# A change to a kernel

A Trainium2 kernel in raw Bass. Each change is traced through the code before it is run; then its result is given, and at the end why.

## The inputs

From the reference program:

~~~python
kernel_name = 'mk_gnn_preln_d1_gnn_r32_f8d3ec'
~~~

The reference program's inputs, by name, type and shape:

~~~text
x: float32 [50000, 128]
src: int32 [25000]
dst: int32 [25000]
L0_gnn_W1_0: float32 [256, 128]
L0_gnn_b1_0: float32 [128]
L0_gnn_W2_0: float32 [128, 128]
L0_gnn_b2_0: float32 [128]
L0_gnn_ln_g0: float32 [128]
L0_gnn_ln_b0: float32 [128]
L0_gnn_W1_1: float32 [256, 128]
L0_gnn_b1_1: float32 [128]
L0_gnn_W2_1: float32 [128, 128]
L0_gnn_b2_1: float32 [128]
L0_gnn_ln_g1: float32 [128]
L0_gnn_ln_b1: float32 [128]
~~~

## The kernel

This version passes the check below. Parts that the changes do not touch are left out, as marked.

~~~python
from contextlib import ExitStack
import concourse.bass as bass
from concourse import mybir
F32 = mybir.dt.float32
BF16 = mybir.dt.bfloat16
I32 = mybir.dt.int32
ALU = mybir.AluOpType
ACT = mybir.ActivationFunctionType
AX = mybir.AxisListType
P = 128
EPS = 1e-5
SLOPE = 0.01
HALO = 8
WIDE = P + 2 * HALO
K = 4
RX = 4
RM = 3
RB = 3
RW = 6
RO = 3
RC = 3
RH = 4
RP = 3
W = 96
PARTS = 3
HALF = P // 2
def build(nc, x, src, dst, weights, out):
    N, D = x.shape
    E = src.shape[0]
    NODE_TILES = -(-N // P)
    ROW = 2 * P
    PAIRS = -(-E // ROW)
    EDGE_TILES = 2 * PAIRS
    NPAD = -(-N // (4 * P)) * 4 * P
    SUM_TILES = NPAD // P + 1
    GROUPS = EDGE_TILES // K
    assert EDGE_TILES % K == 0
    COLS = K * P
    SLOTS = GROUPS * COLS
    SPAN = HALO + ROW + HALO
    NODE_GROUPS = NPAD // COLS
    assert NODE_GROUPS == 2 * GROUPS
    LINE = 16
    LINES = NODE_TILES // LINE + 1
    STARTS = LINES * LINE
    PB, CB = P.bit_length() - 1, LINE.bit_length() - 1
    AHEAD = 448
    LAST = N - P
    h_dram = [nc.dram_tensor(f"h{l}_rows", [NPAD, D], F32, kind="Internal").ap() for l in range(2)]
    sums_dram = nc.dram_tensor("sums_rows", [SUM_TILES * P, D], F32, kind="Internal").ap()
    dst_dram = nc.dram_tensor("dst_lines", [EDGE_TILES, WIDE], F32, kind="Internal").ap()
    count_dram = nc.dram_tensor("counts", [EDGE_TILES, PARTS, P], BF16, kind="Internal").ap()
    b_dram = nc.dram_tensor("b_rows", [SLOTS + P, D + 1], F32, kind="Internal").ap()
    part_dram = nc.dram_tensor("dst_parts", [2, EDGE_TILES, WIDE], BF16, kind="Internal").ap()
    starts_dram = nc.dram_tensor("starts", [STARTS], I32, kind="Internal").ap()
    with ExitStack() as ctx:
        def sb(name, shape, dt=F32):
            return ctx.enter_context(nc.sbuf_tensor(name, shape, dt))
        def sem(name):
            return ctx.enter_context(nc.semaphore(name))
        def per_layer(name):
            return [sem(f"{name}{l}") for l in range(2)]
        e_h1T = sb("e_h1T", [P, GROUPS, COLS])
        h1_flat = e_h1T[:, :, :].rearrange("p g c -> p (g c)")
        def over(g, shape):
            size = 1
            for n in shape[1:]:
                size *= n
            view = h1_flat[0:shape[0], g * COLS:g * COLS + size]
            names = "abc"[0:len(shape) - 1]
            sizes = {name: n for name, n in zip(names, shape[1:])}
            return view.rearrange(f"p ({' '.join(names)}) -> p {' '.join(names)}", **sizes)
        ident = sb("ident", [P, P])
# ... lines 74 to 98 left out
        LINE_OUT = 16 * (3 + PARTS)
# ... lines 100 to 112 left out
        ones_col = sb("ones_col", [P, 1])
        zero_row = sb("zero_row", [1, COLS], BF16)
        bias_rows = sb("bias_rows", [PARTS, 2, D], BF16)
        node_iota = sb("node_iota", [P, K, P])
        group_neg = sb("group_neg", [P, NODE_GROUPS])
        eps_col = sb("eps_col", [P, 1])
# ... lines 119 to 137 left out
        psum = [ctx.enter_context(nc.psum_tensor(f"psum{i}", [P, K, P], F32)) for i in range(8)]
# ... lines 139 to 153 left out
        MASKS = 9
        CONSTS = 11
        COLS_MADE = 2
# ... lines 157 to 170 left out
        earlier = over(15, [P, P])
# ... lines 172 to 179 left out
        g_root = sb("g_root", [P, 2])
        g_zero = h1_flat[:, 15 * COLS + P:15 * COLS + 2 * P]
        node_in = [sem(f"node_in{k}") for k in range(3)]
        node_vector = [sem(f"node_vector{k}") for k in range(3)]
# ... lines 184 to 190 left out
        NODE_V = [5, 7, 8]
        EDGE_V, EDGE_T = 13, 6
        e_x = sb("e_x", [P, RX, 2, K, D])
        e_n = sb("e_n", [P, 2, K, D])
        e_hT = sb("e_hT", [P, 2, COLS])
        e_hidT = sb("e_hidT", [P, COLS])
        z_rows = e_hidT[:, :].rearrange("p (k d) -> p k d", k=K)
        t_ring = [e_n[:, c, :, :] for c in range(2)] + [e_hT[:, c, :].rearrange("p (k d) -> p k d", k=K) for c in range(2)]
        RT = 4
        part_weights = sb("part_weights", [2, P], BF16)
        e_m = sb("e_m", [P, RM, K, D])
        e_count = sb("e_count", [K * PARTS, RC, COLS], BF16)
        b2_block = sb("b2_block", [K * PARTS, K, D], BF16)
        e_line = sb("e_line", [P, RB, K, WIDE])
        e_same = sb("e_same", [P, RM, K, WIDE])
        e_yT = sb("e_yT", [P, COLS])
        e_zs = sb("e_zs", [P, COLS])
        e_v = sb("e_v", [P, 2, COLS])
        e_yn = sb("e_yn", [P, K, D])
        e_rows = sb("e_rows", [P, RP, K, D + 1])
# ... lines 211 to 215 left out
        RQ = RX + RO + 1
# ... lines 217 to 235 left out
        parts_cut, parts_cast, parts_out, line_spread = sem("parts_cut"), sem("parts_cast"), sem("parts_out"), sem("line_spread")
# ... lines 237 to 252 left out
        b_h, b_z, b_m, b_e, b_f, b_p = psum[0], psum[1], psum[2], psum[5], psum[6], psum[7]
        b_y = (psum[3], psum[4])
        b_done = (b_e, b_f)
        def flat(bank):
            return bank[:, :, :].rearrange("p a b -> p (a b)")
        b_line = [flat(b)[:, 0:2 * WIDE] for b in (psum[1], psum[2])]
        def b_turn(g):
            return b_e if g < GROUPS - 2 else (b_m, b_h)[g - (GROUPS - 2)]
        def b_place(l, w):
            return b_z if l == 0 and w >= NODE_GROUPS - 6 and w % 2 else b_p
        def wait_apart(eng, semaphore, value):
            eng.wait_ge(semaphore, value)
            eng.sem_inc(waited, 1)
        def sp_general(sp):
            def node_step(k, base, n):
                table = x if k == 0 else sums_dram
                sp.dma_start(g_rows[:, 0, :], table[bass.ds(base, P), :]).then_inc(node_in[k], 16)
                if k == 2:
                    sp.dma_start(g_x[:, :], x[bass.ds(base, P), :]).then_inc(node_in[k], 16)
                wait_apart(sp, node_vector[k], NODE_V[k] * n + NODE_V[k])
                target = (h_dram[0], h_dram[1], out)[k]
                sp.dma_start(target[bass.ds(base, P), :], g_node[:, 4, :]).then_inc(node_out[k], 16)
                wait_apart(sp, node_out[k], 16 * n + 16)
# ... lines 276 to 303 left out
        def scalar_general(act):
            act.wait_ge(weights_made, 1)
            for k in range(3):
                with act.Fori(0, NODE_TILES) as n:
                    act.wait_ge(node_vector[k], NODE_V[k] * n + 2)
                    nc.scalar.activation(g_root[:, 0:1], g_mean[:, 1:2], ACT.Sqrt,
                                         bias=eps_col[:, 0:1]).then_inc(node_root[k], 1)
        def vector_general(dve):
            dve.wait_ge(blanks_made, 4)
            def node_steps(k, n, steps):
                def step(ins):
                    steps[0] += 1
                    ins.then_inc(node_vector[k], 1)
                    wait_apart(dve, node_vector[k], NODE_V[k] * n + steps[0])
                dve.wait_ge(node_in[k], (16 if k < 2 else 32) * n + (16 if k < 2 else 32))
                step(nc.vector.bn_stats(g_stats[:, :], g_rows[:, 0, :]))
                step(nc.vector.bn_aggr(g_mean[:, :], g_stats[:, :]))
# ... lines 321 to 330 left out
                step(nc.vector.tensor_tensor(g_node[:, 2, :], g_node[:, 1, :], vecs[:, k - 1, 3, :], ALU.add))
                last = g_node[:, 4, :] if k == 1 else g_node[:, 3, :]
                step(nc.vector.scalar_tensor_tensor(last, g_node[:, 2, :], SLOPE, g_node[:, 2, :], ALU.mult, ALU.max))
                if k == 2:
                    step(nc.vector.tensor_tensor(g_node[:, 4, :], g_node[:, 3, :], g_x[:, :], ALU.add))
            def edge_steps(l, t):
                count = [0]
                def step(ins):
                    count[0] += 1
                    ins.then_inc(edge_vector[l], 1)
                    wait_apart(dve, edge_vector[l], EDGE_V * t + count[0])
                dst_col = dst_cols[:, bass.ds(t, 1)]
                step(nc.vector.tensor_copy(g_key[:, :], dst_col.to_broadcast([P, P])))
# ... lines 344 to 363 left out
                step(nc.vector.tensor_tensor(g_msg[:, 1, :], psum[5][:, 0, :], g_rows[:, 2, :], ALU.add))
                assert count[0] == EDGE_V
            for k in range(3):
                if k:
# ... lines 368 to 373 left out
        def tensor_general(pe):
            for l in range(2):
                with pe.Fori(0, EDGE_TILES) as t:
                    def after(dve_steps):
                        pe.wait_ge(edge_vector[l], EDGE_V * t + dve_steps)
                    after(1)
                    nc.tensor.transpose(psum[0][:, 0, :], g_key[:, :], ident[:, :]).then_inc(edge_tensor[l], 1)
                    pe.wait_ge(edge_in[l], 48 * t + 48)
                    for c in range(2):
                        last = nc.tensor.transpose(psum[1][:, c, :], g_rows[:, c, :], ident[:, :])
                    last.then_inc(edge_tensor[l], 1)
                    after(8)
                    nc.tensor.matmul(psum[2][:, 0, :], g_hT[:, 0, :], w1d[l][:, :], start=True, stop=False)
                    nc.tensor.matmul(psum[2][:, 0, :], g_hT[:, 1, :], w1[l][:, 1, :], start=False,
                                     stop=True).then_inc(edge_tensor[l], 1)
                    after(10)
                    nc.tensor.transpose(psum[3][:, 0, :], g_hid[:, 1, :], ident[:, :]).then_inc(edge_tensor[l], 1)
                    after(11)
                    nc.tensor.matmul(psum[4][:, 0, :], g_hidT[:, :], w2[l][:, :], start=True,
                                     stop=True).then_inc(edge_tensor[l], 1)
                    after(12)
                    nc.tensor.matmul(psum[5][:, 0, :], g_same[:, 0, :], g_msg[:, 0, :], start=True,
                                     stop=True).then_inc(edge_tensor[l], 1)
        R0, R1 = 6, 4
        LINE_AHEAD = 0
        STEPS = (GROUPS + R0 + 4, GROUPS + R1 + 5)
        ACT_ROWS = GROUPS - 4
        ACT_WINDOWS = GROUPS - 2
        OWN_BANK = GROUPS - 2
        LATE = GROUPS + 2
        def active(g):
            return 0 <= g < GROUPS
        def uses(g, ring):
            return g // ring + 1
        def in_layer(l, g, ring, total):
            return uses(g, ring) + (len(range(g % ring, total, ring)) if l == 1 else 0)
        def need(eng, semaphore, count):
            if count > 0:
                eng.wait_ge(semaphore, count)
        def node_rows(table, first, blocks):
            return table[first:first + blocks * 2 * P, :].rearrange("(b p h) d -> p b (h d)", p=P, h=2)
        def node_tile(tile, blocks):
            return tile[:, 0:2 * blocks, :].rearrange("p (b h) d -> p b (h d)", h=2)
        def rest_of(first):
            blocks = (N - first) // (2 * P)
            return blocks, (N - first) % (2 * P) // 2
        def load_nodes(eng, to, w, signal):
            first = w * COLS
            if first + COLS <= N:
                eng.dma_start(node_tile(to, K // 2), node_rows(x, first, K // 2)).then_inc(signal, 16)
            else:
                blocks, rest = rest_of(first)
                eng.dma_start(node_tile(to, blocks), node_rows(x, first, blocks)).then_inc(signal, 16)
                eng.dma_start(to[0:rest, 2 * blocks:2 * blocks + 2, :],
                              x[N - 2 * rest:N, :].rearrange("(p h) d -> p h d", h=2)).then_inc(signal, 16)
        def loads_of(w):
            return 16 if w * COLS + COLS <= N else 32
        def store_nodes(eng, l, w):
            first = w * COLS
            if l == 0:
                eng.dma_start(h_dram[1][first:first + COLS, :].rearrange("(j p) d -> p j d", p=P),
                              w_out[:, w % RO, :, :]).then_inc(stored[0][w % RO], 16)
                return
            signal, rows = stored[1][w % RQ], x_ring[w % RQ]
            if first + COLS <= N:
                eng.dma_start(node_rows(out, first, K // 2), node_tile(rows, K // 2)).then_inc(signal, 16)
            else:
                blocks, rest = rest_of(first)
                eng.dma_start(node_rows(out, first, blocks), node_tile(rows, blocks)).then_inc(signal, 16)
                eng.dma_start(out[N - 2 * rest:N, :].rearrange("(p h) d -> p h d", h=2),
                              rows[0:rest, 2 * blocks:2 * blocks + 2, :]).then_inc(signal, 16)
        def all_stored(l, slot):
            ring = (RO, RQ)[l]
            return 16 * len(range(slot, NODE_GROUPS, ring)) + (16 if l == 1 and slot == (NODE_GROUPS - 1) % ring else 0)
        def line_parts(b):
            return e_line[0:2, b % RB, :, :].rearrange("p k c -> p (k c)").bitcast(BF16)[:, 0:K * WIDE]
        def windows(u):
            return range(2 * u, 2 * u + 2) if active(u) else ()
        def store_rows(eng, l, r):
            eng.wait_ge(rows_made[l], r + 1)
            eng.dma_start(b_dram[r * COLS:(r + 1) * COLS, :].rearrange("(k p) d -> p k d", p=P),
                          e_rows[:, r % RP, :, :]).then_inc(rows_out[r % RP], 16)
        def rows_landed(eng, l, u):
            last = min(u + 1, GROUPS - 1)
            for q in range(max(last - RP + 1, 0), last + 1):
                eng.wait_ge(rows_out[q % RP], 16 * in_layer(l, q, RP, GROUPS))
        def load_window(eng, starts, l, w):
            need(eng, placed[l], w - RW + 1)
            if l == 1 and w < RW:
                eng.wait_ge(placed[0], NODE_GROUPS)
            eng.load(starts, start_row[0:1, w * K:(w + 1) * K])
            for j in range(K):
                at = eng.snap(starts[j], min_val=0, max_val=E)
                eng.dma_start(w_win[0:W, w % RW, j, :], b_dram[bass.ds(at, W), :]).then_inc(win_in[w % RW], 16)
        def sp_fast(sp):
            starts = [sp.alloc_register(f"start_{j}") for j in range(K)]
            def load_windows(l, u):
                rows_landed(sp, l, u)
                for w in windows(u)[0:1 if l == 0 and u >= ACT_WINDOWS else 2]:
                    load_window(sp, starts, l, w)
            def load_line(l, b):
                need(sp, same_made[0] if l == 0 else line_spread, b - RB + 1)
                if l == 1 and b < RB:
                    sp.wait_ge(same_made[0], GROUPS)
                if l == 0:
                    sp.dma_start(e_line[:, b % RB, :, :].rearrange("p k c -> p (k c)"),
                                 dst_dram[b * K:(b + 1) * K, :].rearrange("k c -> (k c)").partition_broadcast(P)).then_inc(line_in[b % RB], 16)
                else:
                    sp.dma_start(line_parts(b), part_dram[:, b * K:(b + 1) * K, :].rearrange("h k c -> h (k c)")).then_inc(line_in[b % RB], 16)
            def load_count(l, q):
                if q >= RC:
                    if l == 0:
                        sp.wait_ge(y_summed[0], max(q - RC, 1))
                    else:
                        sp.wait_ge(m_finished, q - RC + 1)
                elif l == 1:
                    sp.wait_ge(y_summed[0], GROUPS)
                tiles = count_dram[q * K:(q + 1) * K, :, :]
                if l == 0:
                    sp.dma_start(e_count[0:PARTS, q % RC, :].rearrange("c (k i) -> c k i", k=K), tiles.rearrange("k c i -> c k i")).then_inc(count_in[q % RC], 16)
                else:
                    sp.dma_start(e_count[:, q % RC, 0:P], tiles.rearrange("k c i -> (k c) i")).then_inc(count_in[q % RC], 16)
            sp.wait_ge(parts_cast, 1)
            for h in range(2):
                halves = part_dram[h, :, :].rearrange("(p a) c -> p a c", a=2)
                for a in range(2):
                    sp.dma_start(halves[:, a, :], part_rows[h][:, a * P:a * P + WIDE]).then_inc(parts_out, 16)
            for s in range(-2, STEPS[0] + 1):
                if s == 4:
# ... lines 503 to 519 left out
            for s in range(-2, STEPS[1] + 1):
# ... lines 521 to 524 left out
                if s == -2:
                    sp.wait_ge(parts_out, 64)
                    sp.wait_ge(placed[0], NODE_GROUPS)
                    sp.dma_start(w_win[W:W + 1, :, :, 0:D].rearrange("p w k d -> p (w k) d"), const_rows[0:1, 1, :].unsqueeze(1).to_broadcast([1, RW * K, D])).then_inc(const_out, 16)
                if active(s - R1 - 2):
                    load_windows(1, s - R1 - 2)
            for slot in range(RQ):
                sp.wait_ge(stored[1][slot], all_stored(1, slot))
        def gather_first(pool, g):
            for k in range(K):
                c = g * K + k
                pool.indirect_dma_start(e_x[:, g, 0, k, :], None, x, bass.IndirectOffsetOnAxis(first_dst[:, c:c + 1], 0)).then_inc(xi_in[g], 16)
            if g == 0:
                pool.wait_ge(first_src_in, 16)
            for k in range(K):
                c = g * K + k
                pool.indirect_dma_start(e_x[:, g, 1, k, :], None, x, bass.IndirectOffsetOnAxis(first_src[:, c:c + 1], 0)).then_inc(xj_in[g], 16)
        def gather(pool, l, g):
            table = x if l == 0 else h_dram[1][0:N, :]
            slot = g % RX
            if l == 0:
                need(pool, normed, g - RX + 1)
                need(pool, i_normed, g - RX + 1)
                for k in range(K):
                    pool.indirect_dma_start(e_x[:, slot, 0, k, :], None, table,
                                            bass.IndirectOffsetOnAxis(dst_idx[:, g * K + k:g * K + k + 1], 0)).then_inc(xi_in[slot], 16)
            else:
                need(pool, z_made, g - RX + 1)
                if g < RX:
# ... lines 554 to 557 left out
        def pool_fast(pool):
            for g in range(RX, GROUPS):
                gather(pool, 0, g)
            for slot in range(RO):
                pool.wait_ge(stored[0][slot], all_stored(0, slot))
            for s in range(-2, STEPS[1] + 1):
                if active(s + 2):
                    gather(pool, 1, s + 2)
        def columns(s):
            lo = 0 if active(s - 5) else 4
            hi = 12 if active(s) else 4
            return lo, hi
        norms = [s for s in range(STEPS[0]) if columns(s)[0] < columns(s)[1]]
        def scalar_fast(act):
            starts = [act.alloc_register(f"act_start_{j}") for j in range(K)]
            def take_nodes(w):
                act.wait_ge(placed[0], w + 1)
                if w >= RO:
                    act.wait_ge(stored[0][w % RO], 16 * uses(w - RO, RO))
                nc.scalar.activation(w_out[:, w % RO, :, :], b_place(0, w)[:, :, :], ACT.Copy).then_inc(nodes_made, 1)
                late = w - 2 * (ACT_WINDOWS - 2)
                if late >= 0 and late < 2:
                    rows_landed(act, 0, GROUPS - 1)
                    load_window(act, starts, 0, 2 * (ACT_WINDOWS + late) + 1)
            def raise_nodes(w):
                act.wait_ge(placed[1], w + 1)
                act.wait_ge(nodes_made, NODE_GROUPS + max(w - 1, 0))
                nc.scalar.activation(e_v[:, w % 2, :], flat(b_p), ACT.Copy).then_inc(nodes_sloped, 1)
            def mark_last(l, r):
                if r >= RP:
                    act.wait_ge(rows_out[r % RP], 16 * in_layer(l, r - RP, RP, GROUPS))
                elif l == 1:
                    act.wait_ge(rows_out[r], 16 * len(range(r, GROUPS, RP)))
                return nc.scalar.activation(e_rows[:, r % RP, :, D], last_cols[:, r * K:(r + 1) * K], ACT.Copy)
            for s in range(STEPS[0]):
# ... lines 593 to 604 left out
                if active(g1):
                    act.wait_ge(hj_turned, g1 + 1)
                    need(act, z_summed[0], g1)
                    nc.scalar.activation(e_hT[:, 1, :], flat(b_h), ACT.Relu).then_inc(hj_copied, 1)
                if active(t):
                    act.wait_ge(y_summed[0], t + 1)
                    need(act, y_turned, t)
                    nc.scalar.activation(e_yT[:, :], flat(b_y[t % 2]), ACT.Copy).then_inc(yT_copied[0], 1)
                if active(g1):
                    act.wait_ge(hi_turned, g1 + 1)
                    nc.scalar.activation(e_hT[:, 0, :], flat(b_h), ACT.Relu).then_inc(hi_copied, 1)
                if s in norms:
                    lo, hi = columns(s)
# ... lines 618 to 620 left out
                    nc.scalar.activation(n_root[:, lo:hi], n_var[:, lo:hi], ACT.Sqrt, bias=eps_col[:, 0:1],
                                         scale=1.0 / D).then_inc(rooted[0], 1)
                for w in windows(u)[0:1 if s < LATE else 0]:
                    take_nodes(w)
                if active(n):
# ... lines 626 to 631 left out
                if active(g1):
                    act.wait_ge(z_summed[0], g1 + 1)
                    need(act, hid_made[0], g1)
                    nc.scalar.activation(e_zs[:, :], flat(b_z), ACT.Identity, bias=slope_b1[:, 0:1], scale=SLOPE).then_inc(z_sloped, 1)
                if active(r):
                    mark_last(0, r)
# ... lines 638 to 641 left out
                if active(n):
                    act.wait_ge(n_turned, n + 1)
                    need(act, leaked, n)
                    nc.scalar.activation(e_v[:, 0, :], flat(b_f), ACT.Identity, bias=high_b[:, 0:1], scale=vec_col[:, 2:3])
                    nc.scalar.activation(e_v[:, 1, :], flat(b_f), ACT.Identity, bias=low_b[:, 0:1],
                                         scale=slope_g[:, 0:1]).then_inc(scaled, 1)
                for w in windows(u)[1 if s < LATE else 0:2]:
                    take_nodes(w)
            def load_x(w):
                if w >= RQ:
                    act.wait_ge(stored[1][w % RQ], 16 * uses(w - RQ, RQ))
                elif w < RX:
                    act.wait_ge(i_normed, GROUPS)
                elif w < RX + RO:
                    act.wait_ge(stored[0][w - RX], all_stored(0, w - RX))
                else:
                    act.wait_ge(hid_made[0], GROUPS)
                load_nodes(act, x_ring[w % RQ], w, x_in[w % RQ])
            for s in range(STEPS[1] + 1):
                t, y, n, u = s - 2, s - 3, s - R1, s - R1 - 4
                for w in windows(s - R1 - 6):
                    act.wait_ge(nodes_raised, w + 1)
                    store_nodes(act, 1, w)
# ... lines 665 to 676 left out
                if active(t):
                    act.wait_ge(y_summed[1], t + 1)
                    need(act, m_finished, t)
                    if t == 0:
                        act.wait_ge(y_turned, GROUPS)
                    nc.scalar.activation(e_yT[:, :], flat(b_y[t % 2]), ACT.Copy).then_inc(yT_copied[1], 1)
                if active(y):
                    act.wait_ge(squared, y + 1)
# ... lines 685 to 687 left out
                for w in windows(u)[1:2]:
                    raise_nodes(w)
                for w in windows(s - R1 - 3):
                    load_x(w)
        def vector_fast(dve):
            def one_hot(l, w):
                dve.wait_ge(win_in[w % RW], 64 * in_layer(l, w, RW, NODE_GROUPS))
                need(dve, placed[l], w - RH + 1)
                if l == 1 and w < RH:
                    dve.wait_ge(placed[0], NODE_GROUPS)
                if l == 1:
                    nc.vector.scalar_tensor_tensor(w_oh[0:W, w % RH, :, :], node_iota[0:W, :, :], float(w * COLS),
                                                   w_win[0:W, w % RW, :, D].unsqueeze(2).to_broadcast([W, K, P]),
                                                   ALU.add, ALU.is_equal).then_inc(oh_made[1], 1)
                    return
                nc.vector.tensor_scalar(w_rel[0:W, w % RW, :], w_win[0:W, w % RW, :, D], group_neg[0:W, w:w + 1], None,
                                        ALU.add).then_inc(rel_made[l], 1)
                dve.wait_ge(rel_made[l], w + 1)
                nc.vector.tensor_tensor(w_oh[0:W, w % RH, :, :], node_iota[0:W, :, :],
                                        w_rel[0:W, w % RW, :].unsqueeze(2).to_broadcast([W, K, P]), ALU.is_equal).then_inc(oh_made[l], 1)
            def same(l, m):
# ... lines 709 to 711 left out
                if l == 1:
# ... lines 713 to 715 left out
                    for h in range(2):
                        last = nc.vector.tensor_tensor(e_same[:, m % RM, 2 * h:2 * h + 2, :], b_line[h].rearrange("p (k c) -> p k c", k=2),
                                                       dst_cols[:, m * K + 2 * h:m * K + 2 * h + 2].unsqueeze(2).to_broadcast([P, 2, WIDE]),
                                                       ALU.is_equal)
                    last.then_inc(same_made[1], 1)
                    return
                nc.vector.tensor_tensor(e_same[:, m % RM, :, :], e_line[:, m % RB, :, :],
                                        dst_cols[:, m * K:(m + 1) * K].unsqueeze(2).to_broadcast([P, K, WIDE]),
                                        ALU.is_equal).then_inc(same_made[l], 1)
            def derive_rows():
                hands = [0]
                def step(ins):
                    hands[0] += 1
                    ins.then_inc(row_hand, 1)
                    dve.wait_ge(row_hand, hands[0])
# ... lines 731 to 738 left out
                for p in range(PARTS):
                    step(nc.vector.tensor_copy(part_b[:, :, :], part_f[:, :, :]))
                    if p == 0:
                        step(nc.vector.tensor_scalar(bias_rows[:, :, :], part_b[:, :, :], ident[0:PARTS, p:p + 1], None, ALU.mult))
                    else:
                        step(nc.vector.scalar_tensor_tensor(bias_rows[:, :, :], part_b[:, :, :], ident[0:PARTS, p:p + 1],
                                                            bias_rows[:, :, :], ALU.mult, ALU.add))
                    if p < PARTS - 1:
# ... lines 747 to 750 left out
            for s in range(STEPS[0]):
# ... lines 752 to 805 left out
                if active(g1):
                    dve.wait_ge(z_sloped, g1 + 1)
                    need(dve, m_summed, g1)
                    nc.vector.scalar_tensor_tensor(e_hidT[:, :], flat(b_z), vec_col[:, 0:1], e_zs[:, :], ALU.add,
                                                   ALU.max).then_inc(hid_made[0], 1)
            def leaky_nodes(w):
                dve.wait_ge(nodes_sloped, w + 1)
                need(dve, nodes_raised, w - RT + 1)
                if w == 0:
                    dve.wait_ge(z_summed[0], GROUPS)
                p_all = e_v[:, w % 2, :].rearrange("p (k d) -> p k d", k=K)
                nc.vector.scalar_tensor_tensor(t_ring[w % RT], p_all, SLOPE, p_all, ALU.mult, ALU.max).then_inc(nodes_made, 1)
            def add_x(w):
                dve.wait_ge(nodes_made, NODE_GROUPS + w + 1)
                dve.wait_ge(x_in[w % RQ], 16 * uses(w, RQ) + loads_of(w) - 16)
                nc.vector.tensor_tensor(x_ring[w % RQ], t_ring[w % RT], x_ring[w % RQ], ALU.add).then_inc(nodes_raised, 1)
            for s in range(STEPS[1]):
                n, o, u = s - R1, s - R1 - 3, s - R1 - 5
                if active(n):
                    dve.wait_ge(rooted[1], n + 1)
                    nc.vector.reciprocal(q_inv[:, n % 2, :], q_root[:, n % 2, :]).then_inc(inv_made[1], 1)
                    dve.wait_ge(inv_made[1], n + 1)
                    dve.wait_ge(last_set, n + 1)
                    for k in range(K):
                        last = nc.vector.scalar_tensor_tensor(e_rows[:, n % RP, k, 0:D], b_done[n % 2][:, k, :], q_inv[:, n % 2, k:k + 1],
                                                              g_row[:, :], ALU.mult, ALU.mult)
                    last.then_inc(rows_made[1], 1)
                for w in windows(u):
                    leaky_nodes(w)
                if active(s):
                    dve.wait_ge(z_summed[1], s + 1)
                    dve.wait_ge(xj_in[s % RX], 64 * in_layer(1, s, RX, GROUPS))
                    need(dve, hid_made[1], s)
                    if s == 0:
                        dve.wait_ge(m_summed, GROUPS)
                    nc.vector.tensor_tensor(z_rows[:, :, :], b_h[:, :, :], e_x[:, s % RX, 1, :, :], ALU.add).then_inc(z_made, 1)
                    dve.wait_ge(z_made, s + 1)
                    need(dve, y_summed[1], s - RM + 1)
                    if s == 0:
                        dve.wait_ge(y_summed[0], GROUPS)
                    nc.vector.scalar_tensor_tensor(e_m[:, s % RM, :, :], z_rows[:, :, :], SLOPE, z_rows[:, :, :],
                                                   ALU.mult, ALU.max).then_inc(hid_made[1], 1)
                for w in windows(u):
                    add_x(w)
                if active(s):
                    same(1, s)
                for w in windows(o):
                    one_hot(1, w)
        def tensor_fast(pe):
            def place(l, w):
                pe.wait_ge(oh_made[l], w + 1)
                if l == 0:
                    need(pe, nodes_made, w if b_place(0, w - 1) is b_place(0, w) else w - 1)
                    if b_place(0, w) is b_z:
                        pe.wait_ge(hid_made[0], GROUPS)
                    if w == 0:
                        pe.wait_ge(const_out, 16)
                else:
                    need(pe, nodes_sloped, w)
                    if w == 0:
                        pe.wait_ge(nodes_made, NODE_GROUPS)
                        pe.wait_ge(const_out, 32)
                for j in range(K):
                    if l == 0:
                        last = nc.tensor.matmul(b_place(l, w)[:, j, :], w_oh[0:W + 1, w % RH, j, :], w_win[0:W + 1, w % RW, j, 0:D], start=True,
                                                stop=True)
                    else:
                        at = j % 2 * HALF
                        for h in range(2):
                            last = nc.tensor.matmul(b_p[at:at + HALF, j // 2 * 2 + h, :], w_oh[0:W + 1, w % RH, j, h:P:2],
                                                    w_win[0:W + 1, w % RW, j, 0:D], start=True, stop=True)
                last.then_inc(placed[l], 1)
            def sum_same(l, y, made):
                def add_same(g, k, lo, hi, bank, at, stop):
                    return nc.tensor.matmul(flat(b_y[bank % 2])[:, at:at + hi - lo], e_m[:, g % RM, k, :], e_same[:, g % RM, k, lo:hi],
                                            start=False, stop=stop)
                need(pe, yT_copied[l], y - 1)
                if l == 1 and y < 2:
                    pe.wait_ge(yT_copied[0], GROUPS)
                if l == 0:
                    if y == 0:
                        pe.wait_ge(consts_made, 1)
                    pe.wait_ge(count_in[y % RC], 16 * uses(y, RC))
                    nc.tensor.matmul(flat(b_y[y % 2]), bias_rows[:, 0, :], e_count[0:PARTS, y % RC, :], start=True, stop=False)
                else:
                    nc.tensor.matmul(flat(b_y[y % 2]), zero_row[0:1, 0:P], zero_row[0:1, :], start=True, stop=False)
                pe.wait_ge(made, y + 1)
                pe.wait_ge(same_made[l], y + 1)
                if y:
                    add_same(y, 0, 0, HALO, y - 1, COLS - HALO, True).then_inc(y_summed[l], 1)
                add_same(y, 0, HALO, WIDE, y, 0, False)
                if y:
                    add_same(y - 1, K - 1, WIDE - HALO, WIDE, y, 0, False)
                for k in range(1, K - 1):
                    add_same(y, k, 0, WIDE, y, k * P - HALO, False)
                last = add_same(y, K - 1, 0, WIDE - HALO, y, (K - 1) * P - HALO, y == GROUPS - 1)
                if y == GROUPS - 1:
                    last.then_inc(y_summed[l], 1)
            def turn_sums(t):
                pe.wait_ge(yT_copied[0], t + 1)
                if t < OWN_BANK:
                    need(pe, y_normed, t)
                else:
                    pe.wait_ge(m_made, GROUPS)
                    pe.wait_ge(hi_copied, GROUPS)
                for k in range(K):
                    last = nc.tensor.transpose(b_turn(t)[:, k, :], e_yT[:, k * P:k * P + P], ident[:, :])
                last.then_inc(y_turned, 1)
            for s in range(STEPS[0]):
                g1, g2, y, t, n, r, u = s - 1, s - 2, s - 3, s - 4, s - 5, s - R0, s - R0 - 4
                if active(g2):
                    need(pe, m_made, g2)
                    pe.wait_ge(hid_made[0], g2 + 1)
                    for k in range(K):
                        last = nc.tensor.matmul(b_m[:, k, :], e_hidT[:, k * P:k * P + P], w2[0][:, :], start=True, stop=True)
                    last.then_inc(m_summed, 1)
                if active(g1):
                    pe.wait_ge(normed, g1 + 1)
                    need(pe, hi_copied, g1)
                    for k in range(K):
                        last = nc.tensor.transpose(b_h[:, k, :], e_n[:, 1, k, :], ident[:, :])
                    last.then_inc(hj_turned, 1)
                if active(y):
                    sum_same(0, y, m_made)
                if active(g1):
                    pe.wait_ge(i_normed, g1 + 1)
                    pe.wait_ge(hj_copied, g1 + 1)
                    for k in range(K):
                        last = nc.tensor.transpose(b_h[:, k, :], e_n[:, 0, k, :], ident[:, :])
                    last.then_inc(hi_turned, 1)
                if s < LATE:
                    for w in windows(u)[0:1]:
                        place(0, w)
                if active(g1):
                    need(pe, hid_made[0], g1)
                    nc.tensor.matmul(flat(b_z), w1[0][:, 1, :], e_hT[:, 1, :], start=True, stop=False)
                    pe.wait_ge(hi_copied, g1 + 1)
                    nc.tensor.matmul(flat(b_z), w1d[0][:, :], e_hT[:, 0, :], start=False, stop=True).then_inc(z_summed[0], 1)
                if active(r):
                    pe.wait_ge(leaked, r + 1)
                    need(pe, rows_made[0], r)
                    for k in range(K):
                        last = nc.tensor.matmul(b_f[:, k, :], e_h1T[:, r, k * P:k * P + P], w1[1][:, 1, :], start=True, stop=True)
                    last.then_inc(rows_summed, 1)
                if s < LATE:
                    for w in windows(u)[1:2]:
                        place(0, w)
                if active(t) and t >= OWN_BANK:
                    turn_sums(t)
                if active(n):
                    pe.wait_ge(y_normed, n + 1)
                    need(pe, rows_made[0], n)
                    for k in range(K):
                        last = nc.tensor.transpose(b_f[:, k, :], e_yn[:, k, :], ident[:, :])
                    last.then_inc(n_turned, 1)
                if active(t) and t < OWN_BANK:
                    turn_sums(t)
                if s >= LATE:
                    for w in windows(u):
                        place(0, w)
            for s in range(STEPS[1]):
                y, t, u = s - 1, s - 3, s - R1 - 4
                if active(s):
                    pe.wait_ge(line_in[s % RB], 16 * in_layer(1, s, RB, GROUPS))
                    need(pe, same_made[1], s)
                    if s == 0:
                        pe.wait_ge(m_made, GROUPS)
                        pe.wait_ge(hid_made[0], GROUPS)
                        pe.wait_ge(y_normed, GROUPS)
                        pe.wait_ge(nodes_made, NODE_GROUPS)
                    for h in range(2):
                        last = nc.tensor.matmul(b_line[h], part_weights[:, :], line_parts(s)[:, h * 2 * WIDE:(h + 1) * 2 * WIDE], start=True, stop=True)
                    last.then_inc(line_spread, 1)
                    need(pe, z_made, s)
                    if s == 0:
                        pe.wait_ge(hi_copied, GROUPS)
                        pe.wait_ge(leaked, GROUPS)
                    for k in range(K):
                        last = nc.tensor.matmul(b_h[:, k, :], e_h1T[:, s, k * P:k * P + P], w1d[1][:, :], start=True, stop=True)
                    last.then_inc(z_summed[1], 1)
                for w in windows(u)[0:1]:
                    place(1, w)
                if active(t):
                    need(pe, rows_made[1], t - 1)
                    if t == 0:
                        pe.wait_ge(y_normed, GROUPS)
                    if t == 1:
                        pe.wait_ge(scaled, GROUPS)
                        pe.wait_ge(rows_made[0], GROUPS)
                    pe.wait_ge(count_in[t % RC], 16 * in_layer(1, t, RC, GROUPS))
                    if t == 0:
                        pe.wait_ge(block_out, 16 * K)
                    nc.tensor.matmul(flat(b_done[t % 2]), e_count[:, t % RC, 0:P], b2_block[:, :, :].rearrange("p k d -> p (k d)"), start=True, stop=False)
                    pe.wait_ge(yT_copied[1], t + 1)
                    for k in range(K):
                        last = nc.tensor.matmul(b_done[t % 2][:, k, :], e_yT[:, k * P:k * P + P], w2c[:, :], start=False, stop=(k == K - 1))
                    last.then_inc(m_finished, 1)
                if active(y):
                    sum_same(1, y, hid_made[1])
                for w in windows(u)[1:2]:
                    place(1, w)
        block = ctx.enter_context(nc.Block())
        @block.sync
        def _(sp):
            sp.wait_ge(masks_made, MASKS)
            full, rest = E // ROW, E % ROW
            for c, a in enumerate((src, dst)):
                sp.dma_start(edge_rows[0:full, c, HALO:HALO + ROW],
                             a[0:full * ROW].rearrange("(p c) -> p c", c=ROW)).then_inc(edges_loaded, 16)
                sp.dma_start(edge_rows[full:PAIRS, c, HALO:HALO + rest],
                             a[full * ROW:E].rearrange("(p c) -> p c", p=1)).then_inc(edges_loaded, 16)
            sp.dma_start(edge_rows[0:full - 1, 1, HALO + ROW:SPAN],
                         dst[ROW:full * ROW].rearrange("(p c) -> p c", c=ROW)[:, 0:HALO]).then_inc(edges_loaded, 16)
            sp.dma_start(edge_rows[full - 1:full, 1, HALO + ROW:SPAN],
                         dst[full * ROW:full * ROW + HALO].rearrange("(p c) -> p c", p=1)).then_inc(edges_loaded, 16)
            sp.dma_start(edge_rows[1:full + 1, 1, 0:HALO],
                         dst[0:full * ROW].rearrange("(p c) -> p c", c=ROW)[:, ROW - HALO:ROW]).then_inc(edges_loaded, 16)
            for l in range(2):
                W1, b1, W2, b2, g, b = weights[l]
                sp.dma_start(w1[l][:, :, :], W1.rearrange("(a p) n -> p a n", a=2)).then_inc(weights_loaded, 16)
                sp.dma_start(w2[l][:, :], W2).then_inc(weights_loaded, 16)
                for c, v in enumerate((b1, b2, g, b)):
                    sp.dma_start(vec_row[0:1, l, c, :], v.rearrange("(a d) -> a d", a=1)).then_inc(weights_loaded, 16)
                    if l == 0 and c != 1:
                        sp.dma_start(vec_col[:, c:c + 1], v.rearrange("(d a) -> d a", a=1)).then_inc(weights_loaded, 16)
            sp.wait_ge(edges_cast, 1)
            sp.wait_ge(consts_set, CONSTS)
            lines = dst_dram[:, :].rearrange("(p a) c -> p a c", a=2)
            line = edge_rows_f[:, 1, :]
            sp.dma_start(lines[:, 0, :], line[:, 0:WIDE]).then_inc(line_out, 16)
            sp.dma_start(lines[:, 1, :], line[:, P:P + WIDE]).then_inc(line_out, 16)
            sp.dma_start(b_dram[SLOTS:SLOTS + P, :], blank[:, :]).then_inc(line_out, 16)
            sp.wait_ge(table_made, 1)
# ... lines 1039 to 1054 left out
        def _(pool):
# ... lines 1056 to 1059 left out
            pool.iota(edge_rows[:, 1, HALO + ROW:SPAN], pattern=[[1, HALO]], base=NPAD + P, channel_multiplier=0).then_inc(masks_made, 1)
            pool.memset(ident[:, :], 0.0).then_inc(blanks_made, 1)
            pool.memset(earlier[:, :], 1.0).then_inc(blanks_made, 1)
            pool.memset(lower_lines[:, :], 1.0).then_inc(blanks_made, 1)
            pool.iota(number[:, 0:LINES], pattern=[[1, LINES]], base=0, channel_multiplier=0,
                      allow_small_or_imprecise_dtypes=True).then_inc(masks_made, 1)
            pool.wait_ge(blanks_made, 3)
            pool.affine_select(out=ident[:, :], in_=ident[:, :], compare_op=ALU.not_equal, fill=1.0, base=0,
                               pattern=[[-1, P]], channel_multiplier=1).then_inc(masks_made, 1)
            pool.affine_select(out=lower_lines[:, :], in_=lower_lines[:, :], compare_op=ALU.is_gt, fill=0.0, base=0,
                               pattern=[[1, LINES]], channel_multiplier=-1).then_inc(masks_made, 1)
            pool.iota(even_rate[:, :], pattern=[[P * E // N, NODE_TILES]], base=0, channel_multiplier=0,
                      allow_small_or_imprecise_dtypes=True).then_inc(masks_made, 1)
            pool.iota(group_neg[:, :], pattern=[[-COLS, NODE_GROUPS]], base=0, channel_multiplier=0,
                      allow_small_or_imprecise_dtypes=True).then_inc(masks_made, 1)
            pool.affine_select(out=earlier[:, :], in_=earlier[:, :], compare_op=ALU.is_gt, fill=0.0, base=0,
                               pattern=[[-1, P]], channel_multiplier=1).then_inc(blanks_made, 1)
            pool.iota(lane_dump[:, :], pattern=[[0, 1]], base=NPAD, channel_multiplier=1,
                      allow_small_or_imprecise_dtypes=True).then_inc(blanks_made, 1)
            pool.iota(node_iota[:, :, :], pattern=[[P, K], [1, P]], base=0, channel_multiplier=0,
                      allow_small_or_imprecise_dtypes=True).then_inc(blanks_made, 1)
            pool.wait_ge(first_dst_in, 16)
            for g in range(RX):
# ... lines 1083 to 1091 left out
        def _(act):
            act.dma_start(first_dst[:, :], dst[0:RX * COLS].rearrange("(c p) -> p c", p=P), allow_slow_non_contiguous=True).then_inc(first_dst_in, 16)
            act.dma_start(first_src[:, :], src[0:RX * COLS].rearrange("(c p) -> p c", p=P), allow_slow_non_contiguous=True).then_inc(first_src_in, 16)
            act.wait_ge(consts_set, 1)
            nc.scalar.activation(root_dump[:, :], eps_col[:, :], ACT.Sqrt)
            act.wait_ge(masks_made, MASKS)
            nc.scalar.activation(ident_b[:, :], ident[0:PAIRS, 0:PAIRS], ACT.Copy).then_inc(ident_cast, 1)
            act.wait_ge(dst_taken, 1)
            for k in range(2):
# ... lines 1101 to 1118 left out
        def _(dve):
# ... lines 1120 to 1133 left out
            def step(ins):
                hands[0] += 1
                ins.then_inc(hand, 1)
                dve.wait_ge(hand, hands[0])
# ... lines 1138 to 1153 left out
            for half in range(2):
                ts = slice(half * PAIRS, (half + 1) * PAIRS)
                for to, part, width, op in ((in_line, 0, LINES, ALU.is_equal), (below_col, 1, LINE, ALU.is_lt)):
                    last = nc.vector.tensor_tensor(to[:, ts, 0:width], dst_part[:, part, ts].unsqueeze(2).to_broadcast([P, PAIRS, width]),
                                                   number[:, 0:width].unsqueeze(1).to_broadcast([P, PAIRS, width]), op)
                last.then_inc(counted, 1)
# ... lines 1160 to 1212 left out
        def _(pe):
            pe.wait_ge(masks_made, MASKS)
            pe.wait_ge(edges_cast, 1)
            for k in range(2):
                for c in range(3):
                    at = HALO + k * P + (c == 2)
                    line = edge_rows_f[:, min(c, 1), at:at + P]
                    last = nc.tensor.transpose(psum[k][:, c, 0:PAIRS], line, ident[0:PAIRS, 0:PAIRS])
            last.then_inc(turned, 1)
            for t in range(EDGE_TILES):
# ... lines 1223 to 1228 left out
            pe.wait_ge(wrongs_made, 1)
            nc.tensor.matmul(psum[2][0:1, 0, 0:1], wrongs[:, :], ones_col[0:PAIRS, :], start=True, stop=True)
            pe.wait_ge(lines_counted, 1)
            nc.tensor.matmul(psum[2][0:LINES, 2, 0:1], lower_lines[:, :], line_counts[:, :], start=True, stop=True).then_inc(turned, 1)
            pe.wait_ge(weights_loaded, 16 * 15)
            for l in range(2):
                last = nc.tensor.matmul(psum[3 + l][:, :, :], ones_row[0:1, :], vec_row[0:1, l, :, :], start=True, stop=True)
            last.then_inc(vecs_spread, 1)
            pe.wait_ge(no_edge_made, 1)
            nc.tensor.matmul(psum[5][0:1, 1, :], no_edge_col[:, :], w1[1][:, 0, :], start=True, stop=True).then_inc(const_summed, 1)
            pe.wait_ge(ident_cast, 1)
            pe.wait_ge(shifts_made, 1)
# ... lines 1241 to 1250 left out
def kernel(x, src, dst, L0_gnn_W1_0, L0_gnn_b1_0, L0_gnn_W2_0, L0_gnn_b2_0, L0_gnn_ln_g0, L0_gnn_ln_b0,
# ... lines 1252 to 1260 left out
    for name, a in given.items():
        a = _np.ascontiguousarray(a)
        arrays[f"in_{name}"] = a
        aps[name] = nc.dram_tensor(f"in_{name}", a.shape, mybir.dt.from_np(a.dtype), kind="ExternalInput").ap()
    out = nc.dram_tensor("out", list(aps["x"].shape), F32, kind="ExternalOutput").ap()
# ... lines 1266 to 1270 left out
~~~

## The check

Each version is built for the chip and then run in the instruction-level simulator with its race detector on. The run must end, and the outputs must be finite and agree with the reference within bounds. A version can fail by a data race, a semaphore race, a deadlock, NaN or inf, wrong values, a read of memory that it has not written, or a refusal by the build. The simulator fills memory that was never written with NaN and refuses most reads of bytes that still belong to an earlier tile.

## Change 1, to the kernel above

~~~diff
--- before.py
+++ after.py
@@ -852,6 +852,9 @@
                 for w in windows(o):
                     one_hot(1, w)
         def tensor_fast(pe):
+            ident_bits = ident[:, :].bitcast(BF16)[:, 0:P]
+            iota_bits = node_iota[:, :, :].rearrange("p k d -> p (k d)").bitcast(BF16)[:, 0:COLS]
+            unread = flat(psum[1])[:, 2 * WIDE:COLS]
             def place(l, w):
                 pe.wait_ge(oh_made[l], w + 1)
                 if l == 0:
@@ -875,6 +878,9 @@
                             last = nc.tensor.matmul(b_p[at:at + HALF, j // 2 * 2 + h, :], w_oh[0:W + 1, w % RH, j, h:P:2],
                                                     w_win[0:W + 1, w % RW, j, 0:D], start=True, stop=True)
                 last.then_inc(placed[l], 1)
+            def keep_busy(to, count):
+                for _ in range(count):
+                    nc.tensor.matmul(to, ident_bits, iota_bits[:, 0:to.shape[1]], start=True, stop=True)
             def sum_same(l, y, made):
                 def add_same(g, k, lo, hi, bank, at, stop):
                     return nc.tensor.matmul(flat(b_y[bank % 2])[:, at:at + hi - lo], e_m[:, g % RM, k, :], e_same[:, g % RM, k, lo:hi],
@@ -963,6 +969,7 @@
                 if s >= LATE:
                     for w in windows(u):
                         place(0, w)
+                    keep_busy(flat(b_y[(GROUPS - 2) % 2]), 6)
             for s in range(STEPS[1]):
                 y, t, u = s - 1, s - 3, s - R1 - 4
                 if active(s):
@@ -983,6 +990,7 @@
                     for k in range(K):
                         last = nc.tensor.matmul(b_h[:, k, :], e_h1T[:, s, k * P:k * P + P], w1d[1][:, :], start=True, stop=True)
                     last.then_inc(z_summed[1], 1)
+                    keep_busy(unread, 24 if s < 2 else 10 if s < R1 + 5 else 0)
                 for w in windows(u)[0:1]:
                     place(1, w)
                 if active(t):
~~~

### Trace

1. The diff, in order.
 - Hunk 1 adds the names `ident_bits` (bf16 view of `ident`, [128,128]), `iota_bits` (bf16 view of `node_iota`, [128,512]) and `unread` (`psum[1]`, columns 288 to 511, since WIDE = 144 and COLS = 512).
 - Hunk 2 adds `keep_busy(to, count)`: matmuls with start and stop set, no wait, no increment.
 - Hunk 3 calls it with `b_y[(GROUPS - 2) % 2]`, 6 times, in each layer 0 step with s >= LATE.
 - Hunk 4 calls it with `unread` after `last.then_inc(z_summed[1], 1)`: 24 times for s = 0 and 1, 10 times for s = 2 to 8, then 0.

2. Are the operands legal? The stationary operand is 128 x 128 bf16 and the moving one is 128 x 512 or 128 x 224 bf16, both in SBUF. The output is fp32 in PSUM, at most 512 columns, inside one 2 KiB bank. `ident` becomes 256 bf16 columns, of which 128 are taken; `node_iota` becomes 1024, of which 512 are taken. The shapes close.

3. Can the reinterpreted bits be NaN? An fp32 0 or 1 splits into halves 0 and 0x3F80. Integers up to 511 need eight fraction bits, so a low half is 0 or 0x8000 (minus zero) and a high half is an ordinary bf16. All are finite.

4. Who writes the operands before the read? Pool writes `ident`, and PE opens with `pe.wait_ge(masks_made, MASKS)`. Pool writes `node_iota` under `blanks_made`. DVE reads it in `one_hot`, whose `oh_made` PE awaits in `place(0, 0)`, many steps before LATE. The DVE wait on the iota is not among the printed fast lines, but the existing `one_hot` read needs it equally for its own operands. No printed line rewrites either tensor afterwards.

5. Hunk 3: does ACT still read that bank? Views reach group 15, so GROUPS is at least 16; take 16. LATE = 18 and the target is `b_y[0]`, `psum[3]`. At s = 18, t = 14, and `active(t) and t >= OWN_BANK` runs `turn_sums(14)` ahead of the new matmuls. It waits `yT_copied[0]` >= 15, so ACT's copy of sum 14 out of `psum[3]` is complete. Sum 15 lies in `psum[4]`. Middle trip s = 21 and last trip s = 25: no group with this parity remains, so ACT has no further layer 0 read there.

6. Does hunk 3 damage layer 1? `sum_same(1, 0, ...)` starts `b_y[0]` afresh with the `zero_row` matmul, `start=True`, on the same engine. The Trainium skill (PSUM) states that matmuls complete in program order, so the later start overwrites the filler. The reader, ACT, waits `y_summed[1]`. Hunk 3 closes.

7. Hunk 4: who else uses `psum[1]` in layer 1? `b_line = [flat(b)[:, 0:2 * WIDE] for b in (psum[1], psum[2])]`, so `b_line[0]` is columns 0 to 287 of the bank whose columns 288 to 511 are `unread`. The bytes are disjoint; the bank and all four quadrants are shared.

8. Trip s = 0. PE issues both `b_line` matmuls (`line_spread` = 1), four `b_h` matmuls (`z_summed[1]` = 1), then 24 fillers into `psum[1]`. On DVE, `z_summed[1]` >= 1 frees the z and leaky steps, then `same(1, 0)` reads `b_line[h]` for h = 0. Are the fillers finished by then? They follow the increment that frees DVE and carry none themselves. About 24 x 224 columns at 2.4 GHz is over 2 us, so real overlap is plausible.

9. Could the partly omitted waits of `same` order it? Lines 713-715 are left out. For any unseen wait to cover the fillers, it must go back, directly or through another engine, to a PE increment issued after them. In step s those are `placed[1]`, `m_finished` and `y_summed[1]`. Reuse of the e_same slot calls for only about `y_summed[1]` >= s - 2, which is earlier than the fillers. At s = 0 no layer 1 increment of these three follows the fillers within the step. At s = 1, `y = 0` gives no `y_summed[1]` increment either (`if y:`). Waiting for step 1 from `same(1, 0)` would deadlock, because step 1 needs `same_made[1]` >= 1. So no wait can order the s = 0 pair.

10. The reverse order: `need(pe, same_made[1], s)` separates the fillers of step s from the reads of step s - 1, not from those of step s. A middle trip, s = 5, has the same opening with 10 fillers; s = 9 and later have none.

11. Do disjoint columns excuse it? The Trainium skill (PSUM) says a TensorE write and a VectorE read in one bank and quadrant collide even at disjoint columns, and to guard by bank. The filler's `start=True` clears only written bits; both `b_line` groups are already stopped, so values alone would survive.

12. Other places: no semaphore is added, so there is no new deadlock or semaphore race, and no SBUF is allocated. The ranking has one fault: PE fillers in `psum[1]` against DVE's `b_line[0]` read, unordered from s = 0 of layer 1. The forecast is a PSUM bank conflict reported as a data race; the remaining doubt is whether the detector judges by bank or by bytes.

Verdict before the run: it fails with a data race (chance of passing: 22 in 100).

### Result

The version failed with a data race.

~~~text
PsumBankConflict: PSUM bank conflict (core 0): DVE READ(psum1) and the earlier PE WRITE(psum1) both use PSUM bank 1, partitions 0-31, and nothing orders them: the earlier instruction is PE instruction #2307 and engine DVE is only synchronized with PE instructions through #2283.
Prior Instruction I-21156 :  PE Matmult out=[dt.float32@psum1_set+288:[[512, 128], [1, 224]]] in=[dt.bfloat16@node_iota_set:[[1024, 128], [1, 224]], dt.bfloat16@ident_set:[[256, 128], [1, 128]]] start_tensor_calc=True stop_tensor_calc=True tile_size=(128, 128) tile_position=(0, 0) 
Current Instruction I-15572 : DVE TensorTensor wait:S[line_spread]>=1 out=[dt.float32@e_same_set:[[1728, 128], [1, 288]]] in=[dt.float32@psum1_set:[[512, 128], [1, 288]], dt.float32@dst_cols_set:[[196, 128], [1, 2], [0, 144]]] op=AluOpType.is_equal 
~~~

## Trying a fix

Step 8 found it. PE #2307 is the last of 24 fillers, #2284 to #2307, at `psum1_set+288`; DVE, synchronized through #2283, is `same(1, 0)` reading columns 0 to 287 of bank 1. The target must be a bank without readers then: `b_p`, until `place(1, 0)`.

~~~diff
--- before.py
+++ after.py
@@ -855,5 +855,5 @@
             ident_bits = ident[:, :].bitcast(BF16)[:, 0:P]
             iota_bits = node_iota[:, :, :].rearrange("p k d -> p (k d)").bitcast(BF16)[:, 0:COLS]
-            unread = flat(psum[1])[:, 2 * WIDE:COLS]
+            unread = flat(b_p)[:, 2 * WIDE:COLS]
             def place(l, w):
                 pe.wait_ge(oh_made[l], w + 1)
~~~

Before the first filler PE waits `nodes_made` >= NODE_GROUPS, so the layer 0 copies out of `b_p` are done. Fillers end at s = 8, just ahead of `place(1, 0)`, whose `start=True` matmuls overwrite them in queue order; ACT's read awaits `placed[1]`. No count or space changes. The risks are a left-out reader of `psum[7]` and a second conflict in hunk 3's bank. Chance of passing: 90 in 100.

The patched version passed the check.

The pass bears out that `b_p` has no conflicting access up to s = 8, left-out lines included; the patched version was not run on a chip. The patch cures the fault: no other engine uses the bank while it is filled, and no wait is added. It gives up nothing, since all fillers keep their count, their width and their place in PE's queue. Hunk 3 passed together with this change and was not tested alone.

## Why change 1 failed

The deciding rule, in the message and the Trainium skill (PSUM) alike, is that between two engines ordering is needed per bank and quadrant, whichever columns are touched. Before the change the last write to `psum[1]` ahead of that read was covered by `line_spread`, and the next one stood behind `need(pe, same_made[1], s)`. Such a collision ends the run with status 1004 and mostly gives the reader wrong data, so a chip would be harmed whenever the two overlap (not run).

The trace in hindsight. Steps 7 to 9 decided it, and they hold: a shared bank, fillers after the last increment that frees DVE, and no later PE increment that `same(1, 0)` could await without deadlock. That argument covered the left-out lines of `same` as well.

Step 5 rested on a guess, "take 16". The `dst_cols` row of 196 in the message makes 49 groups likely. Then LATE = 51 and hunk 3 fills `psum[4]`. At s = 51 `turn_sums(47)` awaits `yT_copied[0]` >= 48 ahead of the fillers, so the same wait closes it. Step 6 then names the wrong bank and restart as well: the filler in `psum[4]` is overwritten by the `start=True` matmul of `sum_same(1, 1)`, with the same outcome.

The first result settles the closing doubt: between two engines in PSUM the detector judges by bank and partitions, not by bytes. The patched version shows that a bank with no reader at that time is enough, without a new wait.

To carry over. When filler matmuls are aimed at unused columns of a PSUM bank, check every other engine's access to that whole bank and quadrant. For example, find a wait that covers the fillers themselves, since an increment issued before them does not, or choose a bank that no other engine uses until a later, awaited matmul and whose earlier uses by other engines PE has already waited for.
